# A change to a kernel

A Trainium2 kernel in raw Bass. Each change is traced through the code before it is run; then its result is given, and at the end why.

## The inputs

From the reference program:

~~~python
kernel_name = 'mk_decoder_postln_d1_seqx_r2_d645f7'
~~~

The reference program's inputs, by name, type and shape:

~~~text
x: float32 [32, 100, 512]
ctx_1024: float32 [32, 722, 512]
L0_attn_Wq: float32 [512, 512]
L0_attn_Wk: float32 [512, 512]
L0_attn_Wv: float32 [512, 512]
L0_attn_Wo: float32 [512, 512]
L0_attn_bo: float32 [512]
L0_attn_w: float32 [16]
L0_attn_v: float32 [16]
L0_xattn_Wq: float32 [512, 512]
L0_xattn_bq: float32 [512]
L0_xattn_Wk: float32 [512, 512]
L0_xattn_bk: float32 [512]
L0_xattn_Wv: float32 [512, 512]
L0_xattn_bv: float32 [512]
L0_xattn_Wo: float32 [512, 512]
L0_xattn_bo: float32 [512]
L0_ffn_w_gate: int32 [1536, 512]
L0_ffn_w_up: int32 [1536, 512]
L0_ffn_w_down: int32 [512, 1536]
~~~

## The kernel

This version passes the check below. Parts that the changes do not touch are left out, as marked.

~~~python
from contextlib import ExitStack
import math
import concourse.bass as bass
from concourse import mybir
B, T, S, D, H = 32, 100, 722, 512, 16
HD = D // H
F = 1536
P = 128
KD = D // P
KF = F // P
N = B * T
GT = 640
# ... lines 13 to 16 left out
QUADS = H // 4
# ... lines 18 to 20 left out
ISQ = float(HD) ** -0.5
# ... lines 22 to 31 left out
def wait(eng, sem, value):
    if isinstance(value, int) and value <= 0:
        return
    eng.wait_ge(sem, value)
# ... lines 36 to 40 left out
def col(base, width):
    return slice(base, base + width) if isinstance(base, int) else bass.ds(base, width)
# ... lines 43 to 50 left out
class Split:
    def __init__(self, sb, name, shape):
        self.parts = [sb(name + "_high", shape, F32R), sb(name + "_low", shape, F32R)]
# ... lines 54 to 59 left out
    def load(sp, which=every):
# ... lines 61 to 70 left out
        for n in which:
            for k in chunks:
                wait(dve, sem_high, KD * n + k + 1)
                wait(dve, sem_loaded[n % 2], loaded(n))
                dve.tensor_tensor(targets[n][1][:, k, :], staging[n % 2][:, k, :],
                                  targets[n][0][:, k, :].bitcast(F32), ALU.subtract).then_inc(sem_low, 1)
    return load, high, low
def phase_self_attention(nc, sem, passed, xT, wq, wk, wv, w, v, q_d, k_d, v_d, o_d, x, bo, bq, x1_d, cq_d, raws, cross_w,
                         w_gate, w_up, w_down, biggest):
    next_w = raws[0:2]
    HALVES = 2 * KD
    UNITS = 2 * HALVES + TT
    TOTAL = NG * UNITS
    BEFORE = 11
    V_RING = 3
# ... lines 86 to 92 stand in the diff
    with ExitStack() as ctx, ExitStack() as of_attention, ExitStack() as of_units, ExitStack() as of_outputs:
        def sb(name, shape, dt=F32):
            return of_attention.enter_context(nc.sbuf_tensor("A_" + name, shape, dt))
        def right(held, name, shape, dt=F32):
            return held.enter_context(nc.sbuf_tensor(name, shape, dt, side="right"))
        def unit_sb(name, shape, dt=F32):
            return right(of_units, "A_" + name, shape, dt)
        def out_sb(name, shape, dt=F32):
            return right(of_outputs, "C_" + name, shape, dt)
        def psum(name):
            return ctx.enter_context(nc.psum_tensor("A_" + name, [P, 512], F32))
        staging = [right(ctx, f"wstage{i}", [P, KD, D]) for i in range(2)]
        ident = cross_w("ident", [P, P], F32)
        minus_half = cross_w("minus_half", [P, 1], F32)
        largest = cross_w("biggest1", [P, 1], F32), cross_w("biggest_all", [P, 1], F32), cross_w("inexact", [P, 1], I32)
        W = [Split(unit_sb, n, [P, KD, D]) for n in ("wq", "wk", "wv")]
        wv_raw = unit_sb("wv_raw", [P, KD, D])
        xraw = unit_sb("xraw", [P, KD, GT])
        xs = [Split(unit_sb, f"x{i}", [P, KD, GT]) for i in range(2)]
        qk_out = [[unit_sb(f"{n}_out{h}", [P, KD, HALF]) for h in range(2)] for n in "qk"]
        v_out = [unit_sb(f"v_out{i}", [P, D]) for i in range(V_RING)]
        of_units.close()
        wb, vb, ev = (sb(n, [T, H]) for n in ("wb", "vb", "ev"))
        dist_i, dist = sb("dist_i", [T, T], I32), sb("dist", [T, T])
        rhat = sb("rhat", [T, H, T])
        qs = [sb(f"q{i}", [P, QUADS, T]) for i in range(2)]
# ... lines 119 to 126 stand in the diff
        ps_s = ctx.enter_context(nc.psum_tensor("A_ps_s", [P, 4, 512], F32))
        ps_t, ps_o = psum("ps_t"), psum("ps_o")
        ps_a = [psum(f"ps_a{i}") for i in range(2)]
        ps_u = [*ps_a, ps_t]
        first_loaded = [sem("A_first_loaded0"), sem("A_first_loaded1")]
        x_loaded, x_high, x_low = sem("A_x_loaded"), sem("A_x_high"), sem("A_x_low")
        first_high, first_low = sem("A_first_high"), sem("A_first_low")
        wq_loaded = [sem(f"A_wq_loaded{m}") for m in range(KD)]
        w_loaded = [None, *[sem(f"A_w_loaded{n}") for n in (1, 2)]]
        w_high, w_low, rows_loaded = sem("A_w_high"), sem("A_w_low"), sem("A_rows_loaded")
        next_loaded, consts = sem("A_next_loaded"), sem("A_consts")
        arg_done, arg_exp, rhat_step, rhat_done = (sem("A_" + n) for n in ("arg_done", "arg_exp", "rhat_step", "rhat_done"))
        unit_done, unit_out = sem("A_unit_done"), sem("A_unit_out")
        qk_stored = [[sem(f"A_{n}_stored{h}") for h in range(2)] for n in "qk"]
        v_stored = [sem(f"A_v_stored{i}") for i in range(V_RING)]
        qk_loaded = [sem("A_qk_loaded0"), sem("A_qk_loaded1")]
        v_loaded = [sem(f"A_v_loaded{i}") for i in range(3)]
# ... lines 144 to 150 stand in the diff
        def block_of(r):
            h = 0 if r < HALVES else 1
            r -= 0 if h == 0 else HALVES + 2
            return r // KD, r % KD, h
        def units_before(s):
            return min(TOTAL, BEFORE + -(-TOTAL * s // B))
        def slot(s, i):
            first, last = units_before(s), units_before(s + 1)
            return range(min(first + i, last), min(first + i + 1, last) if i < 3 else last)
        assert units_before(LAST_UNITS) < units_before(LAST_UNITS + 1) == TOTAL
        for s in range(B):
            g, r = divmod(s * T + T - 1, GT)
            assert units_before(s) > UNITS * g + (HALVES - 1 if r < HALF else 2 * HALVES + 1)
            assert units_before(s + 1) > UNITS * g + V_UNIT[r // P]
# ... lines 165 to 197 left out
        with nc.Block() as block:
# ... lines 199 to 201 left out
            def _(sp):
# ... lines 203 to 212 left out
                        n = TT * g + V_UNIT.index(r)
                        sp.wait_ge(unit_out, u + 1)
                        sp.dma_start(v_d[col(n * P, P), :], v_out[n % V_RING][:, :]).then_inc(v_stored[n % V_RING], 16)
                        return
                    which, m, h = block_of(r)
                    if m == KD - 1:
                        sp.wait_ge(unit_out, u + 1)
                        sp.dma_start(tiled[which][:, :, col(g * GT + h * HALF, HALF)], qk_out[which][h][:, :, :])\
                          .then_inc(qk_stored[which][h], 16)
                def load_qk(b):
                    g, r = divmod(b * T + T - 1, GT)
                    wait(sp, s_done, b - 1)
                    for which, dst in ((0, qs), (1, ks)):
                        sp.wait_ge(qk_stored[which][r // HALF], 16 * (g + 1))
# ... lines 227 to 245 stand in the diff
                def load_o(g):
                    wait(sp, o_low, TT * g)
                    sp.dma_start(oraw[:, :, :], o_d.rearrange("(k p) t -> p k t", p=P)[:, :, col(g * GT, GT)])\
                      .then_inc(o_loaded, 16)
                def load_x1(g):
                    wait(sp, r_done, TT * g)
                    sp.dma_start(xb[:, :, :], x[col(g * GT, GT), :].rearrange("(i p) n -> p i n", p=P))\
                      .then_inc(xb_loaded, 16)
                def store(g):
                    sp.wait_ge(x1_done, TT * (g + 1))
                    sp.dma_start(x1_d[col(g * GT, GT), :].rearrange("(i p) n -> p i n", p=P), x1[:, :, :])\
                      .then_inc(x1_stored, 16)
                def store_q(g):
                    for m in range(KD):
# ... lines 260 to 276 left out
                            sp.dma_start(staging[0][:, :, m * P:(m + 1) * P],
                                         wq.rearrange("(k p) n -> p k n", p=P)[:, :, m * P:(m + 1) * P])\
                              .then_inc(wq_loaded[m], 16)
                sp.dma_start(staging[1][:, :, :], wk.rearrange("(k p) n -> p k n", p=P)).then_inc(w_loaded[1], 16)
                for row, dst in ((w, wb), (v, vb)):
                    sp.dma_start(dst[:, :], row.rearrange("(a h) -> a h", a=1).broadcast_to([T, H])).then_inc(rows_loaded, 16)
                sp.dma_start(wv_raw[:, :, :], wv.rearrange("(k p) n -> p k n", p=P)).then_inc(w_loaded[2], 16)
                load_x(1)
                for n, raw in enumerate(next_w):
                    sp.wait_ge(w_low, KD * (n + 1))
                    if n > 0:
                        sp.dma_start(staging[n][:, :, :], raw.rearrange("(k p) n -> p k n", p=P)).then_inc(next_loaded, 16)
                        continue
                    for m in range(4):
# ... lines 291 to 312 stand in the diff
                            for h in range(2):
                                sp.wait_ge(qk_stored[which][h], 16 * NG)
                        for i in range(V_RING):
                            sp.wait_ge(v_stored[i], 16 * ((TT * NG - i + V_RING - 1) // V_RING))
                        sp.sem_inc(a_freed, 1)
                        load_o(0)
                        load_x1(0)
                        sp.dma_start(bo_b[:, :], bo.rearrange("(a n) -> a n", a=1).broadcast_to([P, D]))\
                          .then_inc(b_loaded, 16)
                        sp.dma_start(bq_c[:, :], bq).then_inc(b_loaded, 16)
                load_o(1)
                store_o(B - 1)
                load_x1(1)
                store(0)
# ... lines 327 to 345 left out
            def _(pool):
                pool.iota(dist_i[:, :], [[-1, T]], base=0, channel_multiplier=1).then_inc(consts, 1)
                pool.memset(ident[:, :], 0.0).then_inc(consts, 1)
                pool.wait_ge(consts, 2)
                pool.affine_select(out=ident[:, :], in_=ident[:, :], compare_op=ALU.not_equal, fill=1.0,
                                   base=0, pattern=[[-1, P]], channel_multiplier=1).then_inc(consts, 1)
                def split_x(g, k):
                    if k == 0:
                        wait(pool, unit_done, UNITS * (g - 1))
                        pool.wait_ge(x_loaded, 16 * g)
                    pool.tensor_copy(xs[g % 2][0][:, k, :], xraw[:, k, :]).then_inc(x_high, 1)
                    pool.wait_ge(x_high, 2 + KD * (g - 1) + k)
                    pool.tensor_tensor(xs[g % 2][1][:, k, :], xraw[:, k, :], xs[g % 2][0][:, k, :].bitcast(F32),
                                       ALU.subtract).then_inc(x_low, 1)
                def normalise(b, half):
                    pool.wait_ge(inv_done, 2 * b + half + 1)
# ... lines 362 to 367 stand in the diff
                    pool.tensor_tensor(xb[:, i, :], xb[:, i, :], bo_b[:, :], ALU.add).then_inc(xb_done, 1)
                pool.memset(minus_half[:, :], -0.5).then_inc(consts, 1)
                second = slice(HALF, GT)
                pool.wait_ge(first_loaded[1], 16)
                pool.wait_ge(w_low, KD)
                pool.tensor_copy(xs[0][0][:, :, second], xraw[:, :, second]).then_inc(x_high, 1)
                pool.wait_ge(x_high, 1)
                pool.tensor_tensor(xs[0][1][:, :, second], xraw[:, :, second], xs[0][0][:, :, second].bitcast(F32),
                                   ALU.subtract).then_inc(x_low, 1)
                for k in range(KD):
# ... lines 378 to 392 stand in the diff
                pool.wait_ge(b_loaded, 32)
                for g in range(NG):
                    add_bias(g, 0)
                    add_bias(g, 1)
                    for i in range(TT):
                        n = TT * g + i
                        pool.wait_ge(eps_done, n + 1)
                        wait(pool, x1_done, n - 1)
                        pool.tensor_tensor(rstd[n % 2][:, :], var_eps[n % 2][:, :], minus_half[:, :], ALU.pow)\
                            .then_inc(rstd_done, 1)
                        if i + 2 < TT:
                            add_bias(g, i + 2)
            @block.scalar
            def _(act):
                def high_w(n, k):
                    if n == 0:
                        act.wait_ge(wq_loaded[k], 16)
                        tile = slice(k * P, (k + 1) * P)
# ... lines 411 to 426 left out
                        n = TT * g + V_UNIT.index(r)
                        wait(act, v_stored[n % V_RING], 16 * (n // V_RING))
                        act.activation(v_out[n % V_RING][:, :], ps_u[u % 3][:, 0:D], ACT.Copy).then_inc(unit_out, 1)
                        return
                    which, m, h = block_of(r)
                    if m == 0:
                        wait(act, qk_stored[which][h], 16 * g)
                    act.activation(qk_out[which][h][:, m, :], ps_u[u % 3][:, 0:HALF], ACT.Copy).then_inc(unit_out, 1)
                def exps(b, half):
                    act.wait_ge(max_done, 2 * b + half + 1)
                    wait(act, inv_done, 2 * (b - 1) + half + 1)
                    for i in range(HH):
                        h = HH * half + i
                        head = e[b % 2][0:T, h, 0:T]
# ... lines 441 to 447 stand in the diff
                def high_o(g, i):
                    cols = slice(i * P, (i + 1) * P)
                    act.wait_ge(o_loaded, 16 * (g + 1))
                    wait(act, y_done, TT * (g - 1) + i + 1)
                    act.activation(os[0][:, :, cols], oraw[:, :, cols], ACT.Copy).then_inc(o_high, 1)
                def high_x1(g, i):
                    n = TT * g + i
                    act.wait_ge(tx_done, n + 1)
                    wait(act, q_done, QU * g)
                    act.activation(x1s[0][:, :, i * P:(i + 1) * P],
                                   ps_tx[n % 2].rearrange("p (k c) -> p k c", k=KD), ACT.Copy).then_inc(th_done, 1)
                act.wait_ge(first_loaded[0], 16)
                for k in range(KD):
                    act.activation(xs[0][0][:, k, 0:HALF], xraw[:, k, 0:HALF], ACT.Copy).then_inc(first_high, 1)
# ... lines 462 to 465 left out
                for u in range(units_before(0)):
# ... lines 467 to 469 left out
                    if 1 <= u <= QUADS:
# ... lines 471 to 482 left out
                        act.wait_ge(next_loaded, 80)
                        c_high(act, [0])
                    if s == B - 1:
                        for i in range(TT):
                            high_o(0, i)
                    if s == B:
                        c_high(act, [1])
                for i in range(TT):
                    high_o(1, i)
                for g in range(NG):
                    for i in range(TT):
                        high_x1(g, i)
                    if g + 2 < NG:
                        for i in range(TT):
# ... lines 497 to 503 stand in the diff
                def low_w(n):
                    for k in range(KD):
                        dve.wait_ge(w_high, KD * n + k + 1)
                        if n == 0:
                            dve.wait_ge(wq_loaded[k], 16)
                            tile = slice(k * P, (k + 1) * P)
                            dve.tensor_tensor(W[0][1][:, :, tile], staging[0][:, :, tile],
                                              W[0][0][:, :, tile].bitcast(F32), ALU.subtract).then_inc(w_low, 1)
                            continue
                        raw = (staging[1], wv_raw)[n - 1]
                        dve.wait_ge(w_loaded[n], 16)
                        dve.tensor_tensor(W[n][1][:, k, :], raw[:, k, :], W[n][0][:, k, :].bitcast(F32),
                                          ALU.subtract).then_inc(w_low, 1)
                def table_arguments(m):
# ... lines 518 to 540 left out
                def scale(b):
                    dve.wait_ge(s_done, b + 1)
                    wait(dve, turn_done, 2 * (b - 1))
                    dve.scalar_tensor_tensor(
                        e[b % 2][0:T, :, 0:T].rearrange("p (a m) t -> p a m t", a=4),
                        ps_s[0:T, :, 0:QT].rearrange("p a (m t) -> p a m t", t=T), FLOOR,
                        rhat[:, :, :].rearrange("p (a m) t -> p a m t", a=4), ALU.max, ALU.mult).then_inc(rel_done, 1)
                def maximum(b, half):
                    heads = slice(HH * half, HH * (half + 1))
                    dve.wait_ge(rel_done, b + 1)
                    wait(dve, exp_done, H * (b - 2) + HH * (half + 1))
                    dve.tensor_reduce(neg_max[:, b % 2, heads], e[b % 2][0:T, heads, 0:T], AX.X, ALU.max, negate=True)\
                       .then_inc(max_done, 1)
                def invert_sums(b, half):
                    dve.wait_ge(exp_done, H * b + HH * (half + 1))
                    wait(dve, norm_done, 2 * (b - 1) + half + 1)
# ... lines 557 to 564 stand in the diff
                    cols = slice(i * P, (i + 1) * P)
                    dve.wait_ge(o_high, TT * g + i + 1)
                    dve.wait_ge(o_loaded, 16 * (g + 1))
                    dve.tensor_tensor(os[1][:, :, cols], oraw[:, :, cols], os[0][:, :, cols].bitcast(F32),
                                      ALU.subtract).then_inc(o_low, 1)
                def normalise(n):
                    dve.wait_ge(rstd_done, n + 1)
                    if n >= TT and n % TT == 0:
                        dve.wait_ge(x1_stored, 16 * (n // TT))
                    dve.tensor_scalar(x1[:, n % TT, :], r[n % 2][:, :], mv[n % 2][:, 0:1], rstd[n % 2][:, 0:1],
                                      ALU.subtract, ALU.mult).then_inc(x1_done, 1)
                def norm_tile(g, i):
                    n = TT * g + i
                    s = n % 2
                    dve.wait_ge(y_done, n + 1)
# ... lines 580 to 588 left out
                    if i:
                        normalise(n - 1)
                    if i == TT - 1:
                        normalise(n)
# ... lines 593 to 618 left out
                                          bq_c[:, u // 2:u // 2 + 1], ISQ, ALU.add, ALU.mult).then_inc(qf_done, 1)
                        if u in TURN_AFTER and g + 2 < NG:
                            low_o(g + 2, TURN_AFTER[u])
                        if u in (1, 4, 7) and g < KD:
                            look_at_ints(g, u // 3)
                dve.wait_ge(first_loaded[0], 16)
                for k in range(KD):
                    dve.wait_ge(first_high, k + 1)
                    dve.tensor_tensor(xs[0][1][:, k, 0:HALF], xraw[:, k, 0:HALF], xs[0][0][:, k, 0:HALF].bitcast(F32),
                                      ALU.subtract).then_inc(first_low, 1)
                low_w(0)
                low_w(1)
                for m in range(QUADS):
                    table_arguments(m)
                low_w(2)
# ... lines 634 to 640 stand in the diff
                        scale(c)
                    for half in range(2):
                        if c < B:
                            maximum(c, half)
                        if b >= 0:
                            turn_blocks(b, half)
                    if c < B:
                        invert_sums(c, 0)
                        invert_sums(c, 1)
                    if s == B - 1:
                        dve.wait_ge(a_freed, 1)
                        dve.wait_ge(next_loaded, 80)
                        c_low(dve, [0])
                for i in range(TT):
                    low_o(0, i)
# ... lines 656 to 669 left out
            def _(pe):
# ... lines 671 to 684 left out
                                 lambda a, k: x[a][:, k, i * P:(i + 1) * P],
                                 lambda a, k: W[2][a][:, k, :]).then_inc(unit_done, 1)
                        return
                    which, m, h = block_of(r)
                    pe.wait_ge(w_low, KD * which + m + 1 if which == 0 else 2 * KD)
                    products(pe, out[:, 0:HALF], SPLIT, KD,
                             lambda a, k: W[which][a][:, k, m * P:(m + 1) * P],
                             lambda a, k: x[a][:, k, h * HALF:(h + 1) * HALF]).then_inc(unit_done, 1)
                def scores(b):
                    pe.wait_ge(qk_loaded[b % 2], 32 * (b // 2 + 1))
                    wait(pe, rel_done, b)
                    for m in range(QUADS):
                        for j in range(4):
                            r = slice(HD * j, HD * (j + 1))
# ... lines 699 to 715 stand in the diff
                    pe.wait_ge(o_low, n + 1)
                    wait(pe, r_done, n - 1)
                    products(pe, ps_y[n % 2][:, :], SPLIT, KD,
                             lambda a, k: os[a][:, k, i * P:(i + 1) * P],
                             lambda b, k: norm_w[0][b][:, k, :]).then_inc(y_done, 1)
                def transpose_x1(g, i):
                    n = TT * g + i
                    pe.wait_ge(x1_done, n + 1)
                    wait(pe, tl_done, n - 1)
                    for k in range(KD):
                        last = pe.transpose(ps_tx[n % 2][:, k * P:(k + 1) * P], x1[:, i, k * P:(k + 1) * P],
                                            ident[:, :])
                    last.then_inc(tx_done, 1)
                def project_q(g):
# ... lines 730 to 738 left out
                        if i == 2:
                            pe.wait_ge(w_low_c, KD)
                        project_o(0, i - 2)
                    elif i < 3:
                        wait(pe, unit_out, TOTAL)
                        pe.matmul(ps_a[i % 2][0:T, 0:QT], ident[0:T, 0:T], rhat[:, 0:4, :].rearrange("p m t -> p (m t)"),
                                  start=True, stop=True)
                for u in range(units_before(0)):
                    unit(u)
                pe.wait_ge(consts, 3)
                for s in range(B + 2):
                    for i in range(4):
                        for u in slot(s, i):
                            unit(u)
# ... lines 753 to 765 stand in the diff
                pe.wait_ge(o_done, B)
                for g in range(NG):
                    for i in range(TT):
                        transpose_x1(g, i)
                        if g + 1 < NG:
                            project_o(g + 1, i)
                    if g == 0:
                        pe.wait_ge(w_low_c, 2 * KD)
                    project_q(g)
    return cross, ident, minus_half, *largest
def phase_cross_and_feed_forward(nc, sem, passed, ctxT, cq_d, held, bk, bv, o_d, x1_d, wo, bo, w_gate, w_up, w_down, biggest, out):
    ST = -(-S // P)
    LAST = S - (ST - 1) * P
    PARTS = 3
# ... lines 780 to 782 left out
    PAIRS = H // 2
    KU = 2 * QUADS
    BLOCKS = P // 32
    QB = T // BLOCKS
    RUN = ST * 32
# ... lines 788 to 796 left out
    RESULT_AT = {1: QUADS * B - 2, 5: QUADS * B - 1}
    TURNED_FREE = {5: QUADS * B - 2, 16: QUADS * B - 1}
    FC = F // KD
    CONVERT_AT = {0: (2,), 1: (3,), 2: (4,), 9: (5,), 11: (6,), 13: (7,), 15: (8,), 17: (9,), 19: (10,), 21: (11,)}
    with ExitStack() as ctx:
# ... lines 802 to 821 left out
        ks = rest("D_keys", [P, QUADS, S])
        qraw = rest("D_qraw", [P, QUADS, T])
        qs = rest("D_queries", [P, QUADS, BLOCKS, 32])
        vs = [rest("D_values0", [P, ST, D]), None]
        e = [rest(f"D_e{i}", [P, 2, ST * P]) for i in range(2)]
        turned = [rest(f"D_turned{i}", [P, BLOCKS, 4, RUN]) for i in range(2)]
        vs[1] = rest("D_values1", [P, ST, D])
        pT = [rest(f"D_pT{i}", [P, BLOCKS, 4, RUN]) for i in range(2)]
        oo = [rest(f"D_o{i}", [P, QUADS, T]) for i in range(2)]
# ... lines 831 to 880 left out
        inv_done, turn_done = sem("D_inv_done"), sem("D_turn_done")
        norm_done = [sem("D_norm_done0"), sem("D_norm_done1")]
        moved = [sem(f"D_moved{m}") for m in range(QUADS)]
        pv_done, o_done = sem("D_pv_done"), sem("D_o_done")
# ... lines 885 to 887 left out
        def moved_count(quad):
            return 16 * BLOCKS * BLOCKS * (quad // QUADS + 1)
        def moved_sem(quad):
            return moved[quad % QUADS]
        unit_at, sum_at, piece_at, queries_at = {}, {}, {}, {}
        for b in range(B):
# ... lines 894 to 897 left out
            for m in range(QUADS):
                sum_at[PAIRS * b + 2 * m + SUM_AFTER] = QUADS * b + m
# ... lines 900 to 906 left out
        turn, unit_count, before = {}, {}, []
# ... lines 908 to 913 left out
        def bank(*item):
            return ps_p[0] if item[0] == "o" and item[1] >= TAIL else ps_p[turn[item] % 2]
        def wait_bank(pe, *item):
            if item[0] == "o" and item[1] >= TAIL:
                pe.wait_ge(k_done, KU * B)
                pe.wait_ge(v_done, ST * B)
                pe.wait_ge(o_done, item[1])
# ... lines 921 to 928 left out
            else:
                pe.wait_ge(o_done, b + 1)
# ... lines 931 to 969 left out
        with nc.Block() as block:
# ... lines 971 to 974 left out
            def _(sp):
# ... lines 976 to 981 left out
                def load_q(b):
                    wait(sp, q_done, QUADS * b)
                    sp.dma_start(qraw[:, :, :], q_rows[:, :, col(b * T, T)]).then_inc(q_loaded, 16)
                def store(b):
                    sp.wait_ge(o_done, QUADS * (b + 1))
                    sp.dma_start(o_rows[:, :, col(b * T, T)], oo[b % 2][:, :, :]).then_inc(stored[b % 2], 16)
                def move(quad):
                    sp.wait_ge(turn_done, 4 * quad + 4)
                    wait(sp, pv_done, quad - 1)
                    for d in range(1, BLOCKS):
                        for a in (0, 2, 1, 3):
                            j = (a + d) % BLOCKS
                            sp.dma_start(pT[quad % 2][32 * j:32 * (j + 1), a, :, :],
                                         turned[quad % 2][32 * a:32 * (a + 1), j, :, :]).then_inc(moved_sem(quad), 16)
# ... lines 996 to 1031 left out
                for b in range(B - 1):
                    load_q(b + 1)
                    if b > 0:
                        move(QUADS * b - 1)
# ... lines 1036 to 1038 left out
                    move(QUADS * b)
# ... lines 1040 to 1043 left out
                    move(QUADS * b + 1)
# ... lines 1045 to 1047 left out
                    move(QUADS * b + 2)
                last = QUADS * B - 1
                move(last - 4)
# ... lines 1051 to 1053 left out
                move(last - 3)
                store(B - 2)
                move(last - 2)
# ... lines 1057 to 1059 left out
                move(last - 1)
# ... lines 1061 to 1063 left out
                move(last)
# ... lines 1065 to 1085 left out
            def _(pool):
                def normalise_first(s):
                    pool.wait_ge(inv_done, 2 * s + 1)
                    head = e[s % 2][:, 0, 0:S]
                    pool.tensor_scalar(head, head, inv[:, 2 * (s % 2):2 * (s % 2) + 1], None, ALU.mult)\
                        .then_inc(norm_done[0], 1)
                def block_queries(b, m):
                    pool.wait_ge(q_loaded, 16 * (b + 1))
                    wait(pool, s_done, QUADS * (b - 1) + m + 1)
                    pool.tensor_copy(qs[:, m, :, 0:QB], qraw[:, m, :].rearrange("p (a q) -> p a q", a=BLOCKS))\
# ... lines 1096 to 1104 left out
                last = QUADS * B - 1
                def add_bias(g, i):
# ... lines 1107 to 1110 left out
                    rows = x1_rows(g, i)
                    pool.tensor_tensor(rows, rows, bo_b[:, :], ALU.add).then_inc(x1b_done, 1)
# ... lines 1113 to 1117 left out
                def low_h(g):
                    for u in range(HU):
                        n, (c, h) = HU * g + u, unit(u)
                        if not later(g) and u == 0:
                            pool.wait_ge(turn_done, 2 * STEPS)
                        if not later(g) and u in TURNED_FREE:
                            pool.wait_ge(pv_done, TURNED_FREE[u] + 1)
                        pool.wait_ge(hh_done, n + 1)
                        pool.wait_ge(h_done, n + 1)
                        cols = slice(h * HALF, (h + 1) * HALF)
# ... lines 1128 to 1177 left out
            def _(act):
                def take_keys(b, u):
                    m, (first, end) = u // 2, HALVES[u % 2]
                    act.wait_ge(u_done, unit_count["k", b, u])
                    wait(act, s_done, QUADS * (b - 1) + m + 1)
                    act.activation(ks[:, m, first:end], bank("k", b, u)[:, 0:end - first], ACT.Identity,
                                   bias=bk_c[:, m:m + 1]).then_inc(k_done, 1)
                def take_values(b, i):
                    rows = P if i < ST - 1 else LAST
                    act.wait_ge(u_done, unit_count["v", b, i])
                    if i == 0:
                        wait(act, pv_done, QUADS * (b - 1))
                    act.activation(vs[b % 2][0:rows, i, :], bank("v", b, i)[0:rows, 0:D], ACT.Copy).then_inc(v_done, 1)
                def exps(n):
                    act.wait_ge(max_done, 2 * (n // 2) + 2)
                    wait(act, turn_done, 2 * (n // 2) - 2)
# ... lines 1194 to 1196 left out
                def normalise_second(s):
                    act.wait_ge(inv_done, 2 * s + 2)
                    head = e[s % 2][:, 1, 0:S]
                    act.activation(head, head, ACT.Copy, scale=inv[:, 2 * (s % 2) + 1:2 * (s % 2) + 2])\
                       .then_inc(norm_done[1], 1)
                def move_diagonal(s):
                    quad = s // 2 - 1
                    act.wait_ge(turn_done, 4 * quad + 4)
                    wait(act, pv_done, quad - 1)
                    for a in ((0, 2), (1, 3))[s % 2]:
                        rows = slice(32 * a, 32 * (a + 1))
                        act.dma_start(pT[quad % 2][rows, a, :, :], turned[quad % 2][rows, a, :, :])\
# ... lines 1209 to 1231 left out
                def high_o(g):
# ... lines 1233 to 1235 left out
                    for i in range(TT):
                        cols = slice(i * P, (i + 1) * P)
# ... lines 1238 to 1243 left out
                def silu_and_high(g, convert):
                    def high(u):
                        c, h = unit(u)
                        if not later(g) and u == 0:
                            act.wait_ge(s_done, QUADS * B)
                            act.wait_ge(pv_done, QUADS * (B - 1))
                            act.wait_ge(turn_done, 2 * STEPS)
# ... lines 1251 to 1308 left out
            def _(dve):
# ... lines 1310 to 1314 left out
                def inverse(n):
                    dve.wait_ge(exp_done, n + 1)
                    wait(dve, norm_done[n % 2], n // 2 - 1)
                    dve.reciprocal(inv[:, n % 4:n % 4 + 1], rowsum[:, n % 4:n % 4 + 1]).then_inc(inv_done, 1)
                def turn_blocks(s, h):
                    quad = s // 2
                    dve.wait_ge(norm_done[h], s + 1)
                    if quad > 1:
                        dve.wait_ge(moved_sem(quad - 2), moved_count(quad - 2))
                    dve.transpose(turned[quad % 2][:, :, 2 * (s % 2) + h, :].rearrange("p j (t r) -> p t j r", r=32),
                                  e[s % 2][:, h, :].rearrange("p (t j r) -> p t j r", j=BLOCKS, r=32))\
                       .then_inc(turn_done, 1)
                def take_result(quad):
                    b, m = quad // QUADS, quad % QUADS
                    dve.wait_ge(pv_done, quad + 1)
                    if m == 0:
                        wait(dve, stored[b % 2], 16 * (b // 2))
                    dve.tensor_scalar(oo[b % 2][:, m, :], bank("o", quad, 0)[:, 0:T], bv_c[:, m:m + 1], None, ALU.add)\
                       .then_inc(o_done, 1)
# ... lines 1334 to 1369 left out
                def normalise(name, n, dst):
                    dve.wait_ge(rstd_done[name], n + 1)
                    dve.tensor_scalar(dst, r[name][:, :], mv[name][:, 0:1], rstd[name][:, 0:1],
                                      ALU.subtract, ALU.mult).then_inc(normed[name], 1)
# ... lines 1374 to 1383 left out
                def third_norm(g, i):
                    wait(dve, out_stored[i % 2], 16 * slot_count(g, i))
                    normalise("b", TT * g + i, y[i % 2][:, :])
                def low_o(g):
                    for i in range(TT):
                        cols = slice(i * P, (i + 1) * P)
# ... lines 1390 to 1412 left out
                def body(g):
                    gate(g)
                    low_o(g + 1)
                    for i in range(TT):
# ... lines 1417 to 1419 left out
                        normalise("a", TT * (g + 1) + i, x2[:, i, :])
# ... lines 1421 to 1434 left out
                normalise("a", 0, x2[:, 0, :])
                second_sum(0, 1)
                step(STEPS - 2)
                normalise("a", 1, x2[:, 1, :])
# ... lines 1439 to 1441 left out
                normalise("a", 2, x2[:, 2, :])
                second_sum(0, 3)
                step(STEPS)
                normalise("a", 3, x2[:, 3, :])
# ... lines 1446 to 1448 left out
                normalise("a", 4, x2[:, 4, :])
# ... lines 1450 to 1456 left out
            def _(pe):
                def keys_unit(b, u):
# ... lines 1459 to 1462 left out
                    products(pe, bank("k", b, u)[:, 0:end - first], SPLIT, KD,
                             lambda a, k: W[0][a][:, k, m * P:(m + 1) * P],
                             lambda a, k: cs[b % 2][a][:, k, first:end]).then_inc(u_done, 1)
                def values_unit(b, i):
                    rows = P if i < ST - 1 else LAST
                    wait_bank(pe, "v", b, i)
                    products(pe, bank("v", b, i)[0:rows, 0:D], SPLIT, KD,
                             lambda a, k: cs[b % 2][a][:, k, i * P:i * P + rows],
                             lambda a, k: W[1][a][:, k, :]).then_inc(u_done, 1)
                def scores(quad):
                    b, m = quad // QUADS, quad % QUADS
# ... lines 1474 to 1476 left out
                    def part(j, a):
                        first, end = a * PART, min(a * PART + PART, S)
                        rows = slice(HD * j, HD * (j + 1))
                        return pe.matmul(of_head[:, j, a, 0:end - first],
                                         qs[rows, m, :, :].rearrange("p a q -> p (a q)"), ks[rows, m, first:end],
                                         start=True, stop=True, tile_position=(HD * j, 0))
# ... lines 1483 to 1492 left out
                def weighted_sum(quad):
                    b, m = quad // QUADS, quad % QUADS
                    pe.wait_ge(moved_sem(quad), moved_count(quad))
                    if m == 0:
                        pe.wait_ge(v_done, ST * (b + 1))
                    wait_bank(pe, "o", quad, 0)
                    out = bank("o", quad, 0)
                    for i in range(ST):
                        for j in range(4):
                            c = m * P + j * HD
                            last = pe.matmul(out[HD * j:HD * (j + 1), 0:T], vs[b % 2][:, i, c:c + HD],
                                             pT[quad % 2][:, :, j, 32 * i:32 * i + QB],
                                             start=(i == 0), stop=(i == ST - 1), tile_position=(0, HD * j))
                    last.then_inc(pv_done, 1)
                pe.wait_ge(consts, 6)
                last = QUADS * B - 1
                def project_o(g, i):
# ... lines 1510 to 1512 left out
                    elif i == 0:
# ... lines 1514 to 1517 left out
                        pe.wait_ge(o_done, TAIL)
# ... lines 1519 to 1529 left out
                def feed_forward(w, view):
                    both = ((0, 0), (0, 1))
                    def gate_and_up(g):
                        for u in range(HU):
# ... lines 1534 to 1549 left out
                            if not later(g) and u in RESULT_AT:
                                weighted_sum(RESULT_AT[u])
                    def down(g, i, out=ps_d):
                        n = TT * g + i
                        if not later(g) and i == 0:
                            pe.wait_ge(int_done, PIECES)
                            pe.wait_ge(o_done, QUADS * B)
# ... lines 1557 to 1575 left out
                    weighted_sum(last - 2)
# ... lines 1577 to 1585 left out
                for s in range(FIRST, MAIN + 1):
                    if 0 <= s < STEPS and s % 2 == 0:
                        scores(s // 2)
                    if s in sum_at:
                        weighted_sum(sum_at[s])
# ... lines 1591 to 1598 left out
                weighted_sum(last - 3)
# ... lines 1600 to 1608 left out
        def sem(name):
            return ctx.enter_context(nc.semaphore(name))
# ... lines 1611 to 1654 left out
~~~

## The check

Each version is built for the chip and then run in the instruction-level simulator with its race detector on. The run must end, and the outputs must be finite and agree with the reference within bounds. A version can fail by a data race, a semaphore race, a deadlock, NaN or inf, wrong values, a read of memory that it has not written, or a refusal by the build. The simulator fills memory that was never written with NaN and refuses most reads of bytes that still belong to an earlier tile.

## Change 1, to the kernel above

~~~diff
--- before.py
+++ after.py
@@ -86,7 +86,7 @@
     V_UNIT = (8, 9, 18, 19, 20)
     HH = H // 2
     BLOCKS = P // 32
-    MOVES = BLOCKS * (BLOCKS + 1) // 2
+    MOVES = BLOCKS * (BLOCKS - 1) // 2
     QU = KD * 2
     TURN_AFTER = {0: 0, 2: 1, 3: 2, 5: 3, 6: 4}
     LAST_UNITS = 28
@@ -119,8 +119,8 @@
         ks = [sb(f"k{i}", [P, QUADS, T]) for i in range(2)]
         vs = [sb(f"v{i}", [T, D]) for i in range(3)]
         e = [sb(f"e{i}", [P, H, P]) for i in range(2)]
-        turned = [sb(f"turned{i}", [P, BLOCKS, HH, 32]) for i in range(2)]
-        pT = [sb(f"pT{i}", [P, BLOCKS, HH, 32]) for i in range(2)]
+        turned = sb("turned", [P, BLOCKS, H, 32])
+        pT = sb("pT", [P, BLOCKS, H, 32])
         neg_max = sb("neg_max", [T, 2, H])
         rowsum, inv = sb("rowsum", [T, 2, HH]), sb("inv", [T, 2, HH])
         oo = [sb(f"o{i}", [P, QUADS, T]) for i in range(2)]
@@ -144,7 +144,7 @@
         s_done, rel_done, max_done = (sem("A_" + n) for n in ("s_done", "rel_done", "max_done"))
         exp_done, inv_done, norm_done = (sem("A_" + n) for n in ("exp_done", "inv_done", "norm_done"))
         turn_done, pv_done, o_done = (sem("A_" + n) for n in ("turn_done", "pv_done", "o_done"))
-        moved, cleared = [sem("A_moved0"), sem("A_moved1")], sem("A_cleared")
+        moved, diag_done, cleared = sem("A_moved"), sem("A_diag_done"), sem("A_cleared")
         o_stored = [sem("A_o_stored0"), sem("A_o_stored1")]
         a_freed, b_freed = sem("A_freed"), sem("B_freed")
         ARGS = 2 + H
@@ -227,19 +227,19 @@
                         sp.dma_start(dst[b % 2][:, :, :], tiled[which][:, :, col(b * T, T)]).then_inc(qk_loaded[b % 2], 16)
                 def load_v(b):
                     n = (b * T + T - 1) // P
-                    wait(sp, pv_done, 2 * (b - 2))
+                    wait(sp, pv_done, b - 2)
                     sp.wait_ge(v_stored[n % V_RING], 16 * (n // V_RING + 1))
                     sp.dma_start(vs[b % 3][:, :], v_d[col(b * T, T), :]).then_inc(v_loaded[b % 3], 16)
-                def move(b, half):
-                    sp.wait_ge(turn_done, 2 * b + half + 1)
-                    wait(sp, pv_done, 2 * (b - 1) + half + 1)
+                def move(b):
+                    sp.wait_ge(turn_done, 2 * (b + 1))
+                    wait(sp, pv_done, b)
                     if b == 0:
-                        sp.wait_ge(cleared, 4)
-                    for d in range(BLOCKS):
+                        sp.wait_ge(cleared, 3)
+                    for d in range(1, BLOCKS):
                         for a in range(d, BLOCKS):
                             j = a - d
-                            sp.dma_start(pT[half][32 * j:32 * (j + 1), a, :, :],
-                                         turned[half][32 * a:32 * (a + 1), j, :, :]).then_inc(moved[half], 16)
+                            sp.dma_start(pT[32 * j:32 * (j + 1), a, :, :],
+                                         turned[32 * a:32 * (a + 1), j, :, :]).then_inc(moved, 16)
                 def store_o(b):
                     sp.wait_ge(o_done, b + 1)
                     sp.dma_start(tiled[2][:, :, col(b * T, T)], oo[b % 2][:, :, :]).then_inc(o_stored[b % 2], 16)
@@ -291,22 +291,20 @@
                         sp.dma_start(staging[n][HD * m:HD * (m + 1), :, :],
                                      raw[col(m * P, P), :].rearrange("(j d) n -> d j n", j=4)).then_inc(next_loaded, 16)
                 stored = 0
-                for s in range(B + 2):
+                for s in range(B + 3):
                     while stored < units_before(s):
                         store_unit(stored)
                         stored += 1
                     if s < B:
                         load_qk(s)
-                    if s >= 2:
-                        move(s - 2, 0)
                     if 1 <= s < B + 1:
                         load_v(s - 1)
                     if s in (2, 8, 14):
                         load_x((s + 4) // 6 + 1)
-                    if s >= 2:
-                        move(s - 2, 1)
-                    if s >= 3:
-                        store_o(s - 3)
+                    if 2 <= s < B + 2:
+                        move(s - 2)
+                    if s >= 4:
+                        store_o(s - 4)
                     if s == LAST_UNITS + 1:
                         sp.wait_ge(unit_done, TOTAL)
                         for which in range(2):
@@ -362,6 +360,14 @@
                     part = e[b % 2][0:T, HH * half:HH * (half + 1), 0:T]
                     pool.tensor_tensor(part, part, inv[:, half, :].unsqueeze(2).broadcast_to([T, HH, T]), ALU.mult)\
                         .then_inc(norm_done, 1)
+                def copy_diagonal(b):
+                    pool.wait_ge(turn_done, 2 * (b + 1))
+                    wait(pool, pv_done, b)
+                    pool.wait_ge(norm_done, 2 * min(b + 2, B))
+                    for a in range(BLOCKS):
+                        rows = slice(32 * a, 32 * (a + 1))
+                        pool.tensor_copy(pT[rows, a, :, :], turned[rows, a, :, :]).then_inc(diag_done, 1)
+                    pool.wait_ge(diag_done, BLOCKS * (b + 1))
                 def add_bias(g, i):
                     if i == 0:
                         pool.wait_ge(xb_loaded, 16 * g + 16)
@@ -378,15 +384,17 @@
                     split_x(1, k)
                 for tile in e:
                     pool.memset(tile[:, :, :], 0.0).then_inc(cleared, 1)
-                for tile in pT:
-                    pool.memset(tile[:, :, :, :], 0.0).then_inc(cleared, 1)
+                pool.memset(pT[:, :, :, :], 0.0).then_inc(cleared, 1)
                 pool.wait_ge(rhat_step, 2 * QUADS + 1)
                 pool.affine_select(out=rhat[:, :, :], in_=rhat[:, :, :], compare_op=ALU.is_ge, fill=-MASK,
                                    base=0, pattern=[[0, H], [-1, T]], channel_multiplier=1).then_inc(rhat_done, 1)
-                for s in range(1, B + 1):
-                    b = s - 1
-                    normalise(b, 0)
-                    normalise(b, 1)
+                pool.wait_ge(cleared, 3)
+                for s in range(1, B + 2):
+                    if s <= B:
+                        normalise(s - 1, 0)
+                        normalise(s - 1, 1)
+                    if s >= 2:
+                        copy_diagonal(s - 2)
                     for g in range(2, NG):
                         if 0 <= s - (6 * g - 8) < KD:
                             split_x(g, s - (6 * g - 8))
@@ -441,7 +449,7 @@
                         act.activation(head, head, ACT.Exp, bias=neg_max[:, b % 2, h:h + 1],
                                        accum_out=rowsum[:, half, i:i + 1]).then_inc(exp_done, 1)
                 def take_result(b):
-                    act.wait_ge(pv_done, 2 * (b + 1))
+                    act.wait_ge(pv_done, b + 1)
                     wait(act, o_stored[b % 2], 16 * (b // 2))
                     act.activation(oo[b % 2][:, :, :], ps_o[:, :].rearrange("p (m t) -> p m t", m=QUADS)[:, :, 0:T],
                                    ACT.Copy).then_inc(o_done, 1)
@@ -497,7 +505,7 @@
                             high_o(g + 2, i)
                     if g == 0:
                         act.wait_ge(b_freed, 1)
-                        act.wait_ge(pv_done, 2 * B)
+                        act.wait_ge(pv_done, B)
                         c_high(act, [2, 3])
             @block.vector
             def _(dve):
@@ -557,8 +565,9 @@
                     dve.reciprocal(inv[:, half, :], rowsum[:, half, :]).then_inc(inv_done, 1)
                 def turn_blocks(b, half):
                     dve.wait_ge(norm_done, 2 * b + half + 1)
-                    wait(dve, moved[half], 16 * MOVES * b)
-                    dve.transpose(turned[half][:, :, :, :].rearrange("p j h r -> p h j r"),
+                    wait(dve, moved, 16 * MOVES * b)
+                    wait(dve, diag_done, BLOCKS * b)
+                    dve.transpose(turned[:, :, HH * half:HH * (half + 1), :].rearrange("p j h r -> p h j r"),
                                   e[b % 2][:, HH * half:HH * (half + 1), :].rearrange("p h (j r) -> p h j r", r=32))\
                        .then_inc(turn_done, 1)
                 def low_o(g, i):
@@ -634,7 +643,7 @@
                 for m in range(QUADS):
                     table_rest(m)
                 dve.wait_ge(rhat_done, 1)
-                dve.wait_ge(cleared, 4)
+                dve.wait_ge(cleared, 3)
                 for s in range(1, B + 2):
                     b, c = s - 2, s - 1
                     if c < B:
@@ -699,17 +708,16 @@
                             last = pe.matmul(ps_s[0:T, j, m * T:(m + 1) * T], qs[b % 2][r, m, :], ks[b % 2][r, m, :],
                                              start=True, stop=True, tile_position=(HD * j, 0))
                     last.then_inc(s_done, 1)
-                def weighted_sum(b, half):
-                    if half == 0:
-                        pe.wait_ge(v_loaded[b % 3], 16 * (b // 3 + 1))
-                        wait(pe, o_done, b)
-                    pe.wait_ge(moved[half], 16 * MOVES * (b + 1))
-                    for bank in (2 * half, 2 * half + 1):
+                def weighted_sum(b):
+                    pe.wait_ge(v_loaded[b % 3], 16 * (b // 3 + 1))
+                    wait(pe, o_done, b)
+                    pe.wait_ge(moved, 16 * MOVES * (b + 1))
+                    pe.wait_ge(diag_done, BLOCKS * (b + 1))
+                    for bank in range(QUADS):
                         for m in range(4):
                             c = (4 * m + bank) * HD
                             last = pe.matmul(ps_o[HD * m:HD * (m + 1), bank * P:(bank + 1) * P], vs[b % 3][:, c:c + HD],
-                                             pT[half][0:T, :, 4 * (bank % 2) + m, :], start=True, stop=True,
-                                             tile_position=(0, HD * m))
+                                             pT[0:T, :, 4 * bank + m, :], start=True, stop=True, tile_position=(0, HD * m))
                     last.then_inc(pv_done, 1)
                 def project_o(g, i):
                     n = TT * g + i
@@ -753,13 +761,11 @@
                         if s > LAST_UNITS:
                             between(s, i)
                         if i == 0 and s >= 3:
-                            weighted_sum(s - 3, 1)
+                            weighted_sum(s - 3)
                         if i == 1 and s < B:
                             scores(s)
-                        if i == 2 and s >= 2:
-                            weighted_sum(s - 2, 0)
                 project_o(0, 2)
-                weighted_sum(B - 1, 1)
+                weighted_sum(B - 1)
                 for i in range(3, TT):
                     project_o(0, i)
                 pe.wait_ge(rel_done, B)
~~~

### Trace

1. Hunks, in order.
 - `MOVES`: 10 becomes 6.
 - `turned`, `pT`: two half tiles each become one `[P, BLOCKS, H, 32]` tile.
 - Semaphores: the `moved` pair becomes one `moved` plus `diag_done`.
 - `load_v`: `pv_done` now counts one per batch. `move(b)`: whole batch, `d` from 1.
 - SP loop: range `B + 3`, order `load_v`, `load_x`, `move(s-2)`, `store_o(s-4)`.
 - Pool: new `copy_diagonal`, one `pT` memset, a `cleared` wait, loop to `B + 1`.
 - ACT: `take_result` and the tail wait use the new `pv_done` count.
 - DVE: `turn_blocks` writes a slice of `turned` and waits on `diag_done`; `cleared` 3.
 - PE: one `weighted_sum(b)`, at `s = b + 3` or after the loop.

2. Space and shape. `turned` is 4·16·32·4 = 8192 bytes per partition, against two tiles of 4096; `pT` likewise. The allocation sequence and total stay as they were. The transpose output slice `turned[:, :, 8h:8h+8, :]` has steps 512 (j), 32 (head), 1, still partition plus three dims.

3. Are all needed blocks of `pT` written? The transpose puts e's query block a, key block j at `turned[32a.., j]`. The DMAs cover d=1: (1,0),(2,1),(3,2); d=2: (2,0),(3,1); d=3: (3,0), which makes 6 = `MOVES`. The diagonal a=j comes from `pT[rows, a, :, :], turned[rows, a, :, :]` for a=0..3. Blocks with j>a stay zero from `pool.memset(pT[:, :, :, :], 0.0)`. No later write reaches those zero blocks, so the causal mask holds.

4. Heads. The old operand was half = bank//2 with index `4 * (bank % 2) + m`, global head 8·(bank//2)+4·(bank%2)+m. The new index is `4 * bank + m`, the same number. The V column `(4 * m + bank) * HD` is unchanged. Output columns are bank·128, up to 512 fp32, one PSUM bank; every matmul has `start=True, stop=True` and nothing accumulates, so clearing `has_written` bits does no harm.

5. Legality of the Pool copy. Both operands are SBUF fp32, starting at partitions 0, 32, 64, 96. Each Q7 core reads and writes its own 16 partitions. The Trainium skill warns that successive Pool instructions do not form a barrier between cores; here the memset-to-copy order is closed by `pool.wait_ge(cleared, 3)`, and increments are 2 (e) + 1 (pT) = 3. SP's first `move` and DVE wait for 3 as well.

6. Could `turned` be overwritten while still read? `turn_blocks(b, half)` waits `moved` ≥ 96b and `diag_done` ≥ 4b. For b=1 that is 96 and 4: all six DMAs and all four copies of batch 0. For b=31: 2976 and 124. Both readers have finished. The two halves write disjoint head ranges.

7. Could `pT` be overwritten while PE reads it? `move(b)` and `copy_diagonal(b)` both `wait(..., pv_done, b)`, which means sums 0..b-1 completed; the increment sits on the last matmul, and matmuls complete in program order. PE reads after `moved` ≥ 96(b+1) and `diag_done` ≥ 4(b+1). DMA blocks and diagonal blocks are disjoint bytes. No hole.

8. Can `moved` be met by a mixture of batches, since DMA increments arrive piecemeal? Batch b+1's DMAs need `turn_done` 2(b+2), and `turn_blocks(b+1)` itself waited for 96(b+1). They also need `pv_done` b+1, after PE's own wait. At most one batch of 96 is in flight, and every wait is at its full total. `diag_done` is kept apart by the same two chains.

9. `vs` ring. `load_v(b)` overwrites batch b-3's slot; `wait(sp, pv_done, b - 2)` means sums 0..b-3 are complete. Correct under the new count. The `ps_o` reuse: `wait(pe, o_done, b)` precedes all of batch b's matmuls, and `take_result(b)` waits `pv_done` b+1.

10. First trips for deadlock. SP s=2: `load_qk(2)`, `load_v(1)` (`pv_done` -1, skipped), `load_x(2)`, `move(0)` needing `turn_done` 2. DVE s=2 gives it after `norm_done` 2 from Pool s=1. Pool s=2 runs normalise(1), then `copy_diagonal(0)`: `norm_done` ≥ 4 is already issued by Pool itself. PE s=3 runs sum 0. No cycle.

11. Middle trip s=10. Pool: normalise(9), `copy_diagonal(8)` needing turn 18 (DVE 10) and `pv_done` 8, sum 7 at PE 10, i=0. PE 10 needs `move(7)` (SP 9) and diagonal 7 (Pool 9). Does delaying `split_x` behind the copy starve PE? `split_x(3, ...)` runs at Pool s=10..13; unit 63 lies in slot 15 (units_before(15)=61, (16)=64). Group 4: s=16..19, unit 84 in slot 22. Group 2: s=4..7, unit 42 in slot 9. PE is always later than the Pool trip it needs. `load_x`'s body is left out; its s=8 call can at most need `split_x(2, 3)` at Pool 7, which needs no move later than `move(4)`.

12. Delayed `store_o`. `take_result(b)` needs `store_o(b-2)`, now at SP s=b+2 directly after `move(b)`, and `move(b)` is already required for `pv_done` b+1. `store_o(b-2)` needs only `o_done` b-1. No loop. The o_d read `load_o(0)` at s=29 follows `store_o(25)`, whose `o_done` 26 implies stores through at least batch 22; columns 0..639 need batches 0..6. That store order is closed.

13. Last trips. SP s=33: `move(31)`, `store_o(29)`; s=34: `store_o(30)`; then `load_o(1)`, `store_o(31)`. Pool s=33: `copy_diagonal(31)` with `norm_done` 2·min(33,32)=64, issued at s=32, and `pv_done` 31 from PE 33, i=0. PE: `project_o(0, 2)` needs `r_done` 1; Pool reaches `add_bias` once `copy_diagonal(31)` ends, which does not need `project_o`. Then sum 31 runs. ACT's tail `pv_done` B = 32 is reached. Any user of `pv_done`, `moved` or `cleared` in left-out lines cannot be judged.

14. Weighing. No printed line gives a failure. The riskiest new access is Pool's copy into the single `pT` beside the DMAs and PE; `wait(pool, pv_done, b)` with PE's `diag_done` wait closes it, and `diag_done` in `turn_blocks` protects the source. The forecast is that the version will pass, with residual doubt over left-out waits.

Verdict before the run: it passes the check (chance of passing: 86 in 100).

### Result

The version passed the check. It also gave the right result on a Trainium2 chip.

## Why change 1 passed

A near version failed with a data race:

~~~text
RaceCondition: Serialization hazard (Pool instruction with Q7 core 2 reading SBUF partitions 32-47 then Pool instruction with Q7 core 0 reading SBUF partitions 32-47): the earlier instruction is Pool instruction #27 and engine Pool is only synchronized with Pool instructions through #25 when the current instruction issues; two Q7 cores both reading, or both writing, the same 16 SBUF partitions at the same time can corrupt data and hang the Pool engine (seen on trn2 hardware). Make the Pool engine wait for the earlier instruction's completion before it issues the current one.
Earlier instruction:
[cut]
~~~

From that version to this one:

~~~diff
--- before.py
+++ after.py
@@ -364,7 +364,9 @@
                     pool.wait_ge(turn_done, 2 * (b + 1))
                     wait(pool, pv_done, b)
+                    pool.wait_ge(norm_done, 2 * min(b + 2, B))
                     for a in range(BLOCKS):
                         rows = slice(32 * a, 32 * (a + 1))
                         pool.tensor_copy(pT[rows, a, :, :], turned[rows, a, :, :]).then_inc(diag_done, 1)
+                    pool.wait_ge(diag_done, BLOCKS * (b + 1))
                 def add_bias(g, i):
                     if i == 0:
~~~

The easiest place to break is Pool against itself. `copy_diagonal` adds copies starting at partitions 32, 64 and 96 between Pool instructions that start at 0. Q7 cores are counted from the operand's start partition (settled fact), so core 0 of the copy with `a` = 1 handles partitions 32-47, which core 2 handles in `normalise`.

The rule comes from the near version's message: two cores both reading, or both writing, the same 16 partitions is a hazard unless Pool waits for the earlier instruction. Queue order does not order the cores, as the Trainium skill says of consecutive Pool instructions in its GPSIMD reference.

The near version lacked two lines. Its message has core 2 and then core 0 reading 32-47: likely `normalise(1, 1)` followed by the `a` = 1 copy in `copy_diagonal(0)`.

`pool.wait_ge(norm_done, 2 * min(b + 2, B))` closes that. At `b` = 0 it asks for 4, both halves of batches 0 and 1. At `b` = 31 it asks for 64, all of them.

`pool.wait_ge(diag_done, BLOCKS * (b + 1))` closes the reverse order, copies before the next `normalise` or `split_x` from partition 0. Leaving out only one of the two lines was not run.

The trace in hindsight. The forecast was right, but the deciding risk was not closed by its own line. Steps 6 to 8 soundly order DVE, SP, PE and Pool on `turned` and `pT`.

Step 5 is false: "Each Q7 core reads and writes its own 16 partitions". In the copy starting at 32, core 0 takes 32-47, which is core 2's share in a start-0 instruction. That step closed only memset against copy, through `cleared`; `normalise` against copy was left open. Step 10 reads the `norm_done` wait only for deadlock, and step 14 credits `pv_done`.

Step 11 rested partly on the left-out body of `load_x`, step 13 on left-out users of the counters. The pass settles these doubts for the simulator, and the chip gave the right result.

To carry over. When a change adds Pool compute instructions starting at another partition than their Pool neighbours, count the Q7 cores from each start and look for a Pool wait on completion both before and after the added group.
